# A change to a kernel

A Trainium2 kernel in raw Bass. Each change is traced through the code before it is run; then its result is given, and at the end why.

## The inputs

The reference program's inputs, by name, type and shape:

~~~text
x: float32 [32, 128, 128]
ctx_1024: float32 [32, 128, 128]
mask_1x1xSxS2_ik0: int32 [1, 1, 128, 128]
L0_attn_Wq: float32 [128, 128]
L0_attn_bq: float32 [128]
L0_attn_Wk: float32 [32, 128]
L0_attn_bk: float32 [32]
L0_attn_Wv: float32 [32, 128]
L0_attn_bv: float32 [32]
L0_attn_Wo: float32 [128, 128]
L0_attn_bo: float32 [128]
L0_xattn_w_q: float32 [128, 128]
L0_xattn_b_q: float32 [128]
L0_xattn_w_k: float32 [128, 128]
L0_xattn_b_k: float32 [128]
L0_xattn_w_v: float32 [128, 128]
L0_xattn_b_v: float32 [128]
L0_xattn_w_o: float32 [128, 128]
L0_xattn_b_o: float32 [128]
L0_ffn_sg_w: float32 [256, 128]
L0_ffn_su_w: float32 [256, 128]
L0_ffn_sd_w: float32 [128, 256]
L0_ffn_router_w: float32 [8, 128]
L0_ffn_routing_bias: float32 [8]
L0_ffn_wg: float32 [8, 256, 128]
L0_ffn_wu: float32 [8, 256, 128]
L0_ffn_wd: float32 [8, 128, 256]
L1_attn_Wq: float32 [1024, 128]
L1_attn_Wk: float32 [1024, 128]
L1_attn_Wv: float32 [1024, 128]
L1_attn_Wo: float32 [128, 1024]
L1_attn_rel_bias: float32 [32, 16]
L1_xattn_Wq: float32 [128, 128]
L1_xattn_bq: float32 [128]
L1_xattn_Wk: float32 [128, 128]
L1_xattn_bk: float32 [128]
L1_xattn_Wv: float32 [128, 128]
L1_xattn_bv: float32 [128]
L1_xattn_Wo: float32 [128, 128]
L1_xattn_bo: float32 [128]
L1_ffn_router_w: float32 [128, 8]
L1_ffn_w1: float32 [8, 128, 128]
L1_ffn_w2: float32 [8, 128, 128]
L1_ffn_shared_gate_up: float32 [128, 256]
L1_ffn_shared_down: float32 [128, 128]
L1_ffn_shared_gate_w: float32 [128, 1]
~~~

## The kernel

This version passes the check below. Parts that the changes do not touch are left out, as marked.

~~~python
from contextlib import ExitStack
from dataclasses import dataclass
from typing import Callable
import numpy as np
import concourse.bass as bass
from concourse import mybir
ALU = mybir.AluOpType
ACT = mybir.ActivationFunctionType
AX = mybir.AxisListType
F32 = mybir.dt.float32
F32R = mybir.dt.float32r
BF16 = mybir.dt.bfloat16
I32 = mybir.dt.int32
B, S, D = 32, 128, 128
H, HD = 16, 8
G = 2
# ... lines 17 to 51 left out
def need(engine, semaphore, value):
    if isinstance(value, int) and value <= 0:
        return
    engine.wait_ge(semaphore, value)
# ... lines 56 to 58 left out
class Semaphores:
# ... lines 60 to 75 left out
    def clear(self):
        with self.nc.Block() as block:
            @block.gpsimd
            def _(pool):
# ... lines 80 to 82 left out
class Stage:
    def __init__(self, semaphores, name):
        self.semaphores, self.name = semaphores, name
    def __call__(self, label):
        self.semaphores.made.append(self.semaphores.nc.alloc_semaphore(f"{self.name}_{label}"))
        return self.semaphores.made[-1]
    def keep(self, label):
        self.semaphores.kept.append(self.semaphores.nc.alloc_semaphore(f"{self.name}_{label}"))
        return self.semaphores.kept[-1]
# ... lines 92 to 128 left out
class Prepare:
# ... lines 130 to 142 left out
    def sources(self, found):
        return [(staging[:, cut], source[:, cut]) for staging, source, *_ in found for cut in self.cuts(source.shape[1])]
    def n_early(self):
        return sum(len(self.cuts(source.shape[1])) for _, source, *_ in self.splits[:self.LATE])
    def load(self, engine, step, of_steps, pieces, loaded):
        each = -(-len(pieces) // of_steps)
        for staging, source in pieces[step * each:(step + 1) * each]:
            engine.dma_start(staging, source).then_inc(loaded, 16)
    def spread_bias(self, engine, by_rel_stored):
        source, by_rel_dram, _ = self.by_rel
        copies = KVH * S // D
        engine.dma_start(by_rel_dram.ap().rearrange("h (p i) r -> (h p) i r", i=copies), source[:].unsqueeze(1).to_broadcast([D, copies, RELS])).then_inc(by_rel_stored, 16)
    def load_bias(self, sp, by_rel_stored, bias_loaded):
        _, by_rel_dram, bias = self.by_rel
        sp.wait_ge(by_rel_stored, 16)
        for h in range(KVH):
            sp.dma_start(bias[:, h % 2, h // 2, :], bass.AP(by_rel_dram, h * S * RELS + S - 1, [[RELS - 1, S], [1, S]])).then_inc(bias_loaded, 16)
        sp.wait_ge(bias_loaded, 16 * KVH)
    def take_hi(self, nc, act, i, early_loaded, late_loaded, hi_made):
# ... lines 162 to 165 left out
        whole, hi, _ = self.split_pieces()[i]
# ... lines 167 to 171 left out
    def fold(self, nc, pool, i, folds_loaded, fold_step):
        staging, _, halves, total, factor = self.folds[i]
# ... lines 174 to 182 left out
class Norm:
# ... lines 184 to 201 left out
    def finish(self, nc, pool, slot, batch, n, var_ready, count, finished, step=None, moments=None, var_eps=None):
        ring, these, plain = slice(slot, slot + n), bass.ds(batch, n), slice(0, n)
# ... lines 204 to 211 left out
    def normalise(self, nc, out, x_sb, batch):
        one = bass.ds(batch, 1)
# ... lines 214 to 216 left out
def row(x_sb, batch):
    return x_sb[:, bass.ds(batch, 1), :].rearrange("s a d -> s (a d)")
# ... lines 219 to 287 left out
def head_attention(nc, sem, name, x_sb, norm, ident, identb, QK, layers, mask, scale, prepare, opening, make_lead, staging, make_follow, handed):
    with ExitStack() as ctx:
        tiles = ExitStack()
        def sb(label, shape, dt=F32):
            return tiles.enter_context(nc.sbuf_tensor(f"{name}_{label}", shape, dt))
        def psum(label, shape, dt=F32):
            return tiles.enter_context(nc.psum_tensor(f"{name}_{label}", shape, dt))
# ... lines 295 to 301 left out
        NL = len(layers)
        NB_ALL, NG_ALL = NL * B, NL * NG
        kv_src = [source for _, source in layers]
# ... lines 305 to 307 left out
        xn = sb("xn", [S, G, D])
# ... lines 309 to 326 left out
        if masked:
            mask_in = sb("mask_in", [S, 2, S], I32)
            keep = sb("keep", [S, 2, S])
# ... lines 330 to 336 left out
        loaded, qk_loaded = [sem(f"loaded{i}") for i in range(NL)], [sem(f"qk_loaded{i}") for i in range(NL)]
# ... lines 338 to 352 left out
        qk_stored = [sem.keep(f"qk_stored{p}") for p in range(2)]
# ... lines 354 to 387 left out
        def normed(engine, group):
            engine.wait_ge(rstd_ready, norm.SLOTS // G + NG_ALL - NG + (group + 1) * MG // G)
# ... lines 390 to 413 left out
        def load_vo_weights(engine, i):
            w = layers[i][0]
            for dst, src in ((wv, w["v"]), (wo, w["o"]), (bv, w["bv"]), (bo, w["bo"])):
                engine.dma_start(dst[i][:], src).then_inc(loaded[i], 16)
        def sp_program(sp):
# ... lines 419 to 429 left out
            if masked:
                sp.dma_start(mask_in[:, 0, :], mask[0]).then_inc(loaded[0], 16)
                sp.dma_start(mask_in[:, 1, :], mask[1]).then_inc(loaded[0], 16)
# ... lines 433 to 435 left out
            def emit(t):
# ... lines 437 to 444 left out
                if t.has(-2 * LA, 2 * NG_ALL - 1 - 2 * LA):
# ... lines 446 to 454 left out
                    for lo, hi in WINDOWS:
                        n = (hi - lo) * HD
                        source = bass.AP(qk_dram[p], half * HH * GT, [[H * GT, n], [(PARTS + lo) * D * GT, 2], [1, HH * GT]])
# ... lines 458 to 460 left out
                if kv_src[to] is not None and t.k % 2 == 0 and t.has(-2 * FA, 2 * NG_ALL - 4 - 2 * FA):
# ... lines 462 to 466 left out
                    sp.dma_start(kvT[p][:], kv_src[to][:, bass.ds(t.group(GT, (FA + 1 - to * NG) * GT), GT)]).then_inc(kv_loaded[p], 16)
                if t.reg is None and prepare.splits and t.k in LATE_LOAD:
                    if t.k == LATE_LOAD[0]:
                        sp.wait_ge(prep_lo, Prepare.PIECES)
                    prepare.load(sp, LATE_LOAD.index(t.k), len(LATE_LOAD), prepare.late(), prep_late)
# ... lines 472 to 479 left out
        def pool_program(pool):
# ... lines 481 to 521 left out
            def emit(t):
# ... lines 523 to 525 left out
                if not even and t.has(1 - 2 * FA, 2 * NG_ALL - 1 - 2 * FA):
                    split(t)
                    of = layer_of(t, FA)
                    if t.k == 2 * (of * NG - FA) + 1:
                        pool.wait_ge(loaded[of], 16 * LOADS)
                    pool.wait_ge(xn_ready, t.group(1, FA + 1))
                    xg = x_sb[:, bass.ds(t.group(G, (FA - of * NG) * G), G), :]
# ... lines 533 to 553 left out
        def dve_program(dve):
# ... lines 555 to 559 left out
            def read_masks():
                nc.vector.memset(ones[:], 1.0).then_inc(mask_step, 1)
                dve.wait_ge(loaded[0], 16 * LOADS)
                nc.vector.tensor_scalar(keep[:], mask_in[:], 0.0, None, ALU.not_equal).then_inc(mask_step, 1)
                dve.wait_ge(mask_step, 2)
                nc.vector.tensor_reduce(row_any[:], keep[:, 0, :], AX.X, ALU.max).then_inc(mask_step, 1)
            def make_drops():
# ... lines 567 to 569 left out
                nc.vector.tensor_scalar(keep[:], keep[:], -1.0, 1e30, ALU.add, ALU.mult).then_inc(mask_step, 1)
                dve.wait_ge(mask_step, 6)
                nc.vector.tensor_scalar(drop_q[:], keep[:, 0, :], row_any[:, 0:1], None, ALU.mult).then_inc(mask_step, 1)
                nc.vector.tensor_tensor(drop_k[:], keep[:, 1, :], any_all[:], ALU.mult).then_inc(mask_step, 1)
                dve.wait_ge(mask_step, 8)
            def normalise(t):
# ... lines 576 to 583 left out
                for j in range(G):
                    last = norm.normalise(nc, xn[:, j, :], x_sb, t.group(G, (FA + 1 - layer_of(t, FA + 1) * NG) * G + j))
# ... lines 586 to 652 left out
        def act_program(act):
# ... lines 654 to 662 left out
            def emit(t):
# ... lines 664 to 702 left out
                if prev:
                    of = layer_at(t, -1)
                    if t.k == of * B + 1:
                        act.wait_ge(loaded[of], 16 * LOADS)
# ... lines 707 to 733 left out
        def pe_program(pe):
            if opening is not None:
                pe.wait_ge(opening.ident_step, 3)
            def count_masks():
                pe.wait_ge(mask_step, 3)
                nc.tensor.matmul(ps_xv[:, 0, 0:S], ones[:], keep[:, 1, :], start=True, stop=True).then_inc(mask_step, 1)
# ... lines 740 to 796 left out
            def transpose_x(t):
                pe.wait_ge(xn_ready, t.group(1, FA + 1))
                need(pe, v_ready, t.group(1, VA))
                for j in range(G):
                    last = nc.tensor.transpose(ps_xv[:, 0, j * S:(j + 1) * S], xn[:, j, :], ident[:])
# ... lines 802 to 814 left out
            def project_v(t):
                p, of = slot(t, VA), layer_of(t, VA)
                if t.k == 2 * (of * NG - VA):
                    pe.wait_ge(loaded[of], 16 * LOADS)
# ... lines 819 to 907 left out
def shared_heads(nc, sem, name, x_sb, norm, ident, folded, bias, ctx, bank_scores, bank_pT_v, bank_o, bank_xy, bank_k, bank_q):
    def sb(label, shape, dt=F32, side="left"):
        return ctx.enter_context(nc.sbuf_tensor(f"{name}_{label}", shape, dt, side=side))
    wq, wk, wv, wo = folded
    xn = sb("xn", [S, G, D], side="right")
# ... lines 913 to 951 left out
    def normalise(t):
        need(dve, xT_made, t.group(1, FG + 1))
        for j in range(G):
            last = norm.normalise(nc, xn[:, j, :], x_sb, t.group(G, (FG + 1) * G + j))
# ... lines 956 to 1023 left out
    def pe_step(t):
# ... lines 1025 to 1043 left out
        if front:
            pe.wait_ge(xn_ready, t.group(1, FG + 1))
            need(pe, x_done, t.batch(1, 0))
            for b in range(G):
                last = nc.tensor.transpose(ps_xy[:, b * S:(b + 1) * S], xn[:, b, :], ident[:])
# ... lines 1049 to 1085 left out
    def pe_early(front, part):
        if part == 0:
            pe.wait_ge(xn_ready, front + 1)
            need(pe, qk_ready, 2 * front)
            for b in range(G):
                last = nc.tensor.transpose(ps_k[:, 0, b * S:(b + 1) * S], xn[:, b, :], ident[:])
# ... lines 1092 to 1101 left out
MG = 4
NMG = B // MG
MT = MG * S
EXP = 8
SLOTS = 16
CHUNKS = (
    [(None, True)] * 2 + [(e, True) for e in range(EXP) for _ in range(2)],
# ... lines 1109 to 1142 left out
def experts(nc, sem, name, x_sb, norm, ident, QK, w, small, matrices, layer, out, ctx, normed, over):
# ... lines 1144 to 1147 left out
    n_up = sum(up for _, up in chunks)
# ... lines 1149 to 1152 left out
    def sb(label, shape, dt=F32, stack=ctx):
        return stack.enter_context(nc.sbuf_tensor(f"{name}_{label}", shape, dt))
# ... lines 1155 to 1162 left out
    cT_dram = nc.dram_tensor(f"{name}_cT_dram", (NMG, SLOTS, MG, S), F32).ap()
    share = [sb(f"share{p}", [128, rows, MG, S]) for p in range(2)]
    share_loaded = [sem(f"share_loaded{p}") for p in range(2)]
    def load_share(sp, p, group):
        sp.dma_start(share[p][:].rearrange("f e b t -> f (e b t)").unsqueeze(1),
                     cT_dram[bass.ds(group, 1), 0:rows, :, :].rearrange("g e b t -> g (e b t)").partition_broadcast(128)
# ... lines 1169 to 1171 left out
    xn = [spare[0][:, p].rearrange("s (a d) -> s a d", a=MG) for p in range(2)]
    xnT = [spare[1][:, p] for p in range(2)]
    combine = spare[2][:, 0].rearrange("s (g e b) -> s g e b", e=SLOTS, b=MG)
# ... lines 1175 to 1182 left out
    def psum(label, shape):
        return ctx.enter_context(nc.psum_tensor(f"{name}_{label}", shape, F32))
# ... lines 1185 to 1190 left out
    ps_tok = psum("ps_tok", [S, MG, D])
# ... lines 1192 to 1217 left out
    SECOND = {"logits": (0, 2), "squash": (0, 4), "find0": (0, 6), "mark0": (0, 8), "find1": (0, 9), "mark1": (0, 11), "write": (0, 12),
              "turn": (0, 14), "keep": (0, 15)} if sigmoid_top2 else {
              "logits": (0, 2), "squash": (0, 4), "find0": (0, 7), "mark0": (1, 0), "find1": (1, 2), "mark1": (1, 4), "write": (1, 5),
              "turn": (1, 7), "keep": (1, 8)}
    def second(t, c, stage):
        return t.reg is None and (t.k, c) == SECOND[stage]
    def half_of(h, n):
        return slice(h * n // 2, (h + 1) * n // 2)
# ... lines 1226 to 1233 left out
    def as_group(tile):
        return tile.rearrange("f (b t) -> f b t", b=MG)
# ... lines 1236 to 1238 left out
    def sp_rest(sp):
        def store_combine(h):
            sp.wait_ge(cT_ready, h + 1)
            sp.dma_start(cT_dram.rearrange("(q a) e b t -> (a e b) q t", a=2)[:, half_of(h, 4), :], combineT[:, half_of(h, 4), :]).then_inc(cT_stored, 16)
            sp.wait_ge(cT_stored, 16 * (h + 1))
        store_combine(0)
        for these, semaphore in ((slice(0, HEAD_ROWS), share_head), (slice(HEAD_ROWS, rows), share_loaded[0])):
            sp.dma_start(share[0][:, these].rearrange("f e b t -> f (e b t)").unsqueeze(1),
                         cT_dram[0:1, these, :, :].rearrange("g e b t -> g (e b t)").partition_broadcast(128)).then_inc(semaphore, 16)
        def emit(t):
# ... lines 1249 to 1258 left out
            if is_last and t.has(1, NMG):
                sp.wait_ge(x_added, t.batch(1, 1))
                apart(sp, t, turns_sp)
                these = bass.ds(t.batch(MG, -MG), MG)
# ... lines 1263 to 1266 left out
    def pool_front(pool, t):
        if t.k == -1:
            pool.sem_inc(xl_ready, 1)
        if t.has(0, NMG - 1):
            pool.wait_ge(xh_ready, t.batch(1, 2))
            tokens = bass.ds(t.batch(MT), MT)
            nc.gpsimd.tensor_tensor(xl[:, tokens], xnT[t.k % 2], xh[:, tokens].bitcast(F32), ALU.subtract).then_inc(xl_ready, 1)
    def pool_rest(pool):
        pool_front(pool, Turn(None, NMG - 1))
        over(pool)
        def emit(t):
            for c, (row, up) in enumerate(chunks):
                if not is_last and c in NORM_C and t.has(2, NMG + 1):
                    step = NORM_C.index(c)
# ... lines 1281 to 1283 left out
                    norm.finish(nc, pool, t.k % 2 * MG, t.batch(MG, -2 * MG), MG, var_ready, t.batch(1, -1), rstd_ready, step)
# ... lines 1285 to 1304 left out
    def dve_front(dve, t):
        if t.has(-1, NMG - 2):
            normed(dve, t.k + 1)
            need(dve, xT_made, t.batch(1, 0))
            for j in range(MG):
                last = norm.normalise(nc, xn[(t.k + 1) % 2][:, j, :], x_sb, t.batch(MG, MG + j))
# ... lines 1311 to 1319 left out
    def route_logits(dve, h):
        these = half_of(h, B)
# ... lines 1322 to 1328 left out
    def route_weigh(dve, h):
        these, gate = half_of(h, B), combine[:, half_of(h, NMG), EXP, :]
# ... lines 1331 to 1337 left out
    def route_find(dve, h, choice):
        these = half_of(h, B)
        source, top = (probs, others)[choice][:, these], best[:, choice, these]
# ... lines 1341 to 1343 left out
    def route_mark(dve, h, choice):
        these = half_of(h, B)
        mark = chosen[:, choice, these]
        did(nc.vector.tensor_reduce(place[:, these], hit[:, these], AX.X, ALU.max))
        did(nc.vector.tensor_tensor(mark, hit[:, these], per_token(place[:, these]), ALU.is_equal))
        if choice == 0:
            did(nc.vector.tensor_tensor(others[:, these], probs[:, these], mark, ALU.subtract))
            did(nc.vector.tensor_tensor(others[:, these], others[:, these], mark, ALU.subtract))
    def route_write(dve, h):
        these, groups = half_of(h, B), half_of(h, NMG)
        by_expert = combine[:, groups, 0:EXP, :].rearrange("s g e b -> s g b e")
        weight = probs[:, these].rearrange("s (g b) e -> s g b e", b=MG)
        did(nc.vector.tensor_tensor(hit[:, these], chosen[:, 0, these], chosen[:, 1, these], ALU.add))
        if sigmoid_top2:
# ... lines 1358 to 1360 left out
            factor = total[:, these].rearrange("s (g b) -> s g b", b=MG).unsqueeze(3).to_broadcast([S, NMG // 2, MG, EXP])
        else:
            factor = hit[:, these].rearrange("s (g b) e -> s g b e", b=MG)
# ... lines 1364 to 1377 left out
    def dve_rest(dve):
# ... lines 1379 to 1427 left out
        def emit(t):
            now, prev = t.has(0, NMG - 1), t.has(1, NMG)
            for c in range(C):
# ... lines 1431 to 1436 left out
                if prev and c == ADD_C:
                    dve.wait_ge(y_turned, t.batch(1, 1))
                    nc.vector.tensor_tensor(x_sb[:, bass.ds(t.batch(MG, -MG), MG), :], ps_tok[:], x_sb[:, bass.ds(t.batch(MG, -MG), MG), :],
                                            ALU.add).then_inc(x_added, 1)
                if not is_last and prev and c == ADD_C + 1:
                    dve.wait_ge(x_added, t.batch(1, 1))
                    apart(dve, t, turns_dve)
                    for j in range(MG):
                        last = norm.take_stats(nc, x_sb, (t.k - 1) % 2 * MG + j, t.batch(MG, j - MG))
                    last.then_inc(stats_taken, 1)
                if not is_last and prev and c == ADD_C + 2:
# ... lines 1448 to 1451 left out
                    for j in range(MG):
                        last = norm.aggregate(nc, (t.k - 1) % 2 * MG + j)
# ... lines 1454 to 1456 left out
    def act_front(act, t):
# ... lines 1458 to 1460 left out
        if t.has(0, NMG - 1):
# ... lines 1462 to 1465 left out
            nc.scalar.copy(xh[:, bass.ds(t.batch(MT), MT)], ps_xT[:, t.k % 2, :]).then_inc(xh_ready, 1)
    def route_squash(act, h):
        these = half_of(h, B)
# ... lines 1469 to 1472 left out
        else:
            nc.scalar.activation(probs[:, these], others[:, these], ACT.Exp)
            nc.scalar.activation(combine[:, half_of(h, NMG), EXP, :], logits[:, these, EXP].rearrange("s (g b) -> s g b", b=MG), ACT.Exp,
                                 scale=-1.0).then_inc(squashed, 1)
    def keep_combine(act, h):
        act.wait_ge(cT_made, h + 1)
        nc.scalar.copy(combineT[:, half_of(h, 4), :], ps_cT[:, half_of(h, 4), :]).then_inc(cT_ready, 1)
    def act_route(act):
        route_squash(act, 0)
    def act_rest(act):
# ... lines 1483 to 1500 left out
        def emit(t):
            now, prev = t.has(0, NMG - 1), t.has(1, NMG)
            for c in range(C):
# ... lines 1504 to 1515 left out
                if second(t, c, "keep"):
                    keep_combine(act, 1)
        pair_steps(act, emit, FIRST, LOOP_FROM, LOOP_TO, LAST)
    def pe_front(pe, t):
# ... lines 1520 to 1522 left out
        if t.has(0, NMG - 1):
# ... lines 1524 to 1527 left out
            for j in range(MG):
                last = nc.tensor.transpose(ps_xT[:, t.k % 2, j * S:(j + 1) * S], xn[t.k % 2][:, j, :], ident[:])
            last.then_inc(xT_made, 1)
        if t.has(1, NMG):
# ... lines 1532 to 1534 left out
            for j in range(MG):
                last = nc.tensor.matmul(ps_logits[:, bass.ds(t.batch(MG, j - MG), 1), :].rearrange("s a e -> s (a e)"),
                                        xnT[(t.k - 1) % 2][:, j * S:(j + 1) * S], router[:], start=True, stop=True)
            last.then_inc(logits_made, 1)
    def pe_rest(pe):
# ... lines 1540 to 1545 left out
        def first_products(t, c, group):
            k = (t.k + group) * C + c
            tokens_hi, tokens_lo = (v[:, bass.ds(t.batch(MT, group * MT), MT)] for v in (xh, xl))
# ... lines 1549 to 1567 left out
        def emit(t):
            now, prev = t.has(0, NMG - 1), t.has(1, NMG)
            for c in range(C):
# ... lines 1571 to 1578 left out
                if prev and c == TURN_C:
                    pe.wait_ge(y_copied, t.batch(1, 1))
                    need(pe, x_added, t.batch(1, 0))
                    for j in range(MG):
# ... lines 1583 to 1586 left out
                if second(t, c, "turn"):
                    turn_combine(1)
        def turn_combine(h):
            pe.wait_ge(combined, h + 1)
            for q in (2 * h, 2 * h + 1):
                last = nc.tensor.transpose(ps_cT[:, q, :], combine[:, 2 * q:2 * q + 2].rearrange("s g e b -> s (g e b)"), ident[:])
            last.then_inc(cT_made, 1)
        pe.wait_ge(xl_ready, 2)
        for c in range(EARLY):
            first_products(Turn(None, FIRST), c, 1)
        pe.wait_ge(xh_ready, NMG - 1)
        turn_combine(0)
        for c in range(EARLY, LAG):
            first_products(Turn(None, FIRST), c, 1)
        pe_front(pe, Turn(None, NMG - 1))
        pair_steps(pe, emit, FIRST + 1, LOOP_FROM, LOOP_TO, LAST)
    return Follow(sp_start, None, None, sp_rest, None, pool_front, pool_rest, dve_front, dve_logits, dve_choose, dve_combine, dve_rest,
                  act_front, act_route, act_rest, pe_front, pe_rest)
W = S
HALF_B = B // 2
CLEARS = 13
PER_HALF = (HALF_B * S * 2 + EXP * (W - 1)) // W
COUNTS = 16
F = 256
def sparse_experts(nc, sem, name, x_sb, norm, ident, QK, w, small, matrices, ctx, normed, over, blank, ahead):
    def sb(label, shape, dt=F32, stack=ctx):
        return stack.enter_context(nc.sbuf_tensor(f"{name}_{label}", shape, dt))
    def psum(label, shape):
        return ctx.enter_context(nc.psum_tensor(f"{name}_{label}", shape, F32))
    router, router_bias, rank = small
    gate_up_hi, gate_up_lo, down = matrices
    xh, xl = sb("xh", [D, B * S], F32R), sb("xl", [D, B * S], F32R)
    xnT = [sb(f"xnT{p}", [D, MT]) for p in range(2)]
    logits = sb("logits", [S, B, EXP])
    probs = sb("probs", [S, B, EXP])
    hit = sb("hit", [S, B, EXP])
    others = sb("others", [S, B, EXP])
    chosen = sb("chosen", [S, 2, B, EXP])
    total, place, best = sb("total", [S, B]), sb("place", [S, B]), sb("best", [S, 2, B])
    many = sb("many", [S, 2, HALF_B + 1, EXP], BF16)
    tables = sb("tables", [S, COUNTS + EXP * EXP + PER_HALF + S])
    before, ones = sb("before", [S, S], BF16), sb("ones", [S, S], BF16)
    above = tables[:, 0:COUNTS]
    earlier = tables[:, COUNTS:COUNTS + EXP * EXP].rearrange("s (e i) -> s e i", e=EXP)
    starts = tables[:, COUNTS + EXP * EXP:COUNTS + EXP * EXP + PER_HALF]
    spare = [q[:, 0].rearrange("r h t -> r (h t)").bitcast(F32).rearrange("r (p c) -> r p c", p=2) for q in QK]
    xn = [spare[g // 2][:, g % 2].rearrange("s (a d) -> s a d", a=MG) for g in range(NMG)]
    more = sb("more", [S, EXP, COUNTS])
    tiles = sb("tiles", [S, EXP])
    base_of = sb("base_of", [S, EXP, EXP])
    base = sb("base", [S, EXP])
    where = sb("where", [S, HALF_B, EXP])
    slot = sb("slot", [S, 2, HALF_B])
    index = sb("index", [S, 2, B], I32)
    weight = sb("weight", [S, 2, B])
    ended = sb("ended", [S, PER_HALF, EXP])
    tile_of = sb("tile_of", [S, PER_HALF])
    expert_of = sb("expert_of", [S, 2, PER_HALF], I32)
    act_out = [sb(f"act_out{p}", [S, F]) for p in range(3)]
    hidden = [sb(f"hidden{p}", [S, F]) for p in range(3)]
    hT_hi = [sb(f"hT_hi{p}", [128, F], F32R) for p in range(3)]
    hT_lo = [sb(f"hT_lo{p}", [128, F], F32R) for p in range(3)]
    xs = [sb(f"xs{p}", [S, D]) for p in range(RING)]
    rh = [sb(f"rh{p}", [D, W], F32R) for p in range(3)]
    rl = [sb(f"rl{p}", [D, W], F32R) for p in range(3)]
    y_sb = [sb(f"y_sb{p}", [S, D]) for p in range(RING)]
    GATHERS = 8
    gathered = [sb(f"gathered{p}", [S, D]) for p in range(GATHERS)]
    stats, moments, var_eps = sb("stats", [S, B, 6]), sb("moments", [S, B, 2]), sb("var_eps", [S, B])
    xs_dram = [nc.dram_tensor(f"{name}_xs_dram{h}", (PER_HALF * W, D), F32).ap() for h in range(2)]
    y_dram = [nc.dram_tensor(f"{name}_y_dram{h}", (PER_HALF * W, D), F32).ap() for h in range(2)]
    ps_y0 = psum("ps_y0", [S, MT])
    ps_xT = psum("ps_xT", [D, 2, MT])
    ps_gu = psum("ps_gu", [S, 2, 2 * F])
    ps_hT = psum("ps_hT", [128, 2, MT])
    ps_y1 = psum("ps_y1", [S, MT])
    ps_y = [ps_y1, ps_y0]
    ps_logits = ps_y0[:].rearrange("s (b e) -> s b e", e=SLOTS)
    ps_where = [ps_xT[:, h, 0:(HALF_B + 1) * EXP].rearrange("s (b e) -> s b e", e=EXP) for h in range(2)]
    small_loaded, preset, blanked, cleared = sem("small_loaded"), sem("preset"), sem("blanked"), sem("cleared")
    xn_ready, xT_made, xnT_ready, xh_ready, xl_ready = sem("xn_ready"), sem("xT_made"), sem("xnT_ready"), sem("xh_ready"), sem("xl_ready")
    logits_made, route_step, squashed, marked = sem("logits_made"), sem("route_step"), sem("squashed"), sem("marked")
    counted, placed, mapped = sem("counted"), sem("placed"), sem("mapped")
    scattered = [sem.keep(f"scattered{h}") for h in range(2)]
    xs_loaded = [sem(f"xs_loaded{p}") for p in range(RING)]
    rT_made, rh_ready, rl_ready = sem("rT_made"), sem("rh_ready"), sem("rl_ready")
    first_done, act_ready, hidden_ready, hT_made = sem("first_done"), sem("act_ready"), sem("hidden_ready"), sem("hT_made")
    hi_ready, lo_ready, last_done, half_added, y_out = sem("hi_ready"), sem("lo_ready"), sem("last_done"), sem("half_added"), sem("y_out")
    y_stored = [sem(f"y_stored{p}") for p in range(RING)]
    loaded = [sem.keep(f"gathered{p}") for p in range(GATHERS)]
    mixed, stats_taken, moments_ready, var_ready, rstd_ready = sem("mixed"), sem("stats_taken"), sem("moments_ready"), sem("var_ready"), sem("rstd_ready")
    SHARED = 32
    ROUTED = 2 * PER_HALF
    UNITS_ALL = B + ROUTED
    TURN_IN, LAG, TURN_H = 5, 3, 1
    FIRST, LAST = -LAG, UNITS_ALL
    SECOND = {"logits": 0, "squash": 1, "find0": 3, "mark0": 4, "find1": 5, "mark1": 6, "count": 7, "place": 8, "map": 10}
    MIX_FROM, MIX_EACH = SHARED + PER_HALF + 6, 2
    LEAD_UNIT, LEAD_ALONE, LEAD_MIX = UNITS_ALL - 13, -3, -2
    LEAD_TURNS = {B - 6: 3, B - 4: 5, B - 2: 7}
    LEAD_FRONT, ONE_TURN = (LEAD_UNIT, LEAD_UNIT + 6), LEAD_UNIT
    def routed(u):
        return SHARED <= u < SHARED + ROUTED
    def batch_of(u):
        return u if u < SHARED else u - ROUTED
    def unit_of(b):
        return b if b < SHARED else b + ROUTED
    def exists(u):
        return 0 <= u < UNITS_ALL
    def half_of(u):
        return (u - SHARED) // PER_HALF
    def xT_of(u):
        n = u - SHARED
        return ps_xT[:, 0 if u >= ONE_TURN else n % 2, 0:W]
    def rows_of(dram, u):
        j = (u - SHARED) % PER_HALF
        return dram[half_of(u)][j * W:(j + 1) * W]
    def stored_of(u):
        return (u - SHARED) // RING + 1
    def half(h, n):
        return slice(h * n // 2, (h + 1) * n // 2)
    def sp_start(sp):
        for dst, src in ((router, w["router"]), (router_bias, w["router_bias"]), (rank, w["rank"])):
            sp.dma_start(dst[:], src).then_inc(small_loaded, 16)
    def sp_tables(sp):
        sp.wait_ge(xnT_ready, 2)
        sp.dma_start(tables[:], w["tables"]).then_inc(small_loaded, 16)
    def pool_blank(pool):
        nc.gpsimd.memset(blank, 0.0).then_inc(blanked, 1)
    def sp_clear(sp, i):
        if i == 0:
            sp.wait_ge(blanked, 1)
        n = 6 * B
        for dram in xs_dram:
            to = dram.rearrange("(p r) d -> p (r d)", p=S).rearrange("p (k n) -> p k n", n=n)
            sp.dma_start(to[:, 2 * i:2 * i + 2, :], blank.unsqueeze(1).to_broadcast([S, 2, n])).then_inc(cleared, 16)
    def sp_rest(sp):
        over(sp)
        for u in range(SHARED - 8, UNITS_ALL + 1):
            n = u + 8
            if exists(n) and routed(n):
                sp.wait_ge(scattered[half_of(n)], 16 * 2 * HALF_B)
                need(sp, rT_made, n - SHARED - RING + 1)
                sp.dma_start(xs[n % RING][:], rows_of(xs_dram, n)).then_inc(xs_loaded[n % RING], 16)
            n = u - 1
            if exists(n) and routed(n):
                sp.wait_ge(y_out, n + 1)
                sp.dma_start(rows_of(y_dram, n), y_sb[n % RING][:]).then_inc(y_stored[n % RING], 16)
    def pool_front(pool, t):
        if t.k == -1:
            pool.sem_inc(xl_ready, 1)
        if t.has(0, NMG - 1):
            pool.wait_ge(xh_ready, t.batch(1, 2))
            tokens = bass.ds(t.batch(MT), MT)
            nc.gpsimd.tensor_tensor(xl[:, tokens], xnT[t.k % 2][:], xh[:, tokens].bitcast(F32), ALU.subtract).then_inc(xl_ready, 1)
    def pool_rest(pool):
        def finish(i):
            pool.wait_ge(moments_ready, norm.SLOTS * (i + 1))
            norm.finish(nc, pool, norm.SLOTS * i, norm.SLOTS * i, norm.SLOTS, var_ready, i + 1, rstd_ready, None, moments, var_eps)
        over(pool)
        ahead.lead.pool(At(None, ahead.steps()[0]))
        pool.wait_ge(cleared, 32 * CLEARS)
        for h in range(2):
            pool.wait_ge(placed, h + 1)
            pool.wait_ge(xn_ready, NMG // 2 * (h + 1))
# ... lines 1752 to 1760 stand in the diff
                last = max(u for u in range(SHARED, SHARED + (h + 1) * PER_HALF) if u % RING == p)
                pool.wait_ge(y_stored[p], 16 * stored_of(last))
            for b in range(h * HALF_B, (h + 1) * HALF_B):
                if b == h * HALF_B + 9:
# ... lines 1765 to 1775 stand in the diff
                finish(1)
        for k in range(max(LEAD_TURNS.values()) + 1, ahead.steps().stop):
            ahead.lead.pool(At(None, k))
        finish(3)
        pool.wait_ge(rstd_ready, 4)
    def dve_front(dve, t):
        if t.has(-1, NMG - 2):
            normed(dve, t.k + 1)
            for j in range(MG):
                last = norm.normalise(nc, xn[t.k + 1][:, j, :], x_sb, t.batch(MG, MG + j))
            last.then_inc(xn_ready, 1)
    step = 0
    def did(ins):
        nonlocal step
        step += 1
        ins.then_inc(route_step, 1)
        nc.vector.wait_ge(route_step, step)
    def per_token(v):
        return v.unsqueeze(2).to_broadcast([S, HALF_B, EXP])
    def route_logits(dve, h):
        these = half(h, B)
        dve.wait_ge(logits_made, 1 + (h + 1) * NMG // 2)
        nc.vector.tensor_tensor(logits[:, these], ps_logits[:, these, 0:EXP], router_bias[:, 0:EXP].unsqueeze(1).to_broadcast([S, HALF_B, EXP]),
                                ALU.add).then_inc(squashed, 1)
    def route_find(dve, h, choice):
        these = half(h, B)
        source, top = (probs, others)[choice][:, these], best[:, choice, these]
        if choice == 0:
            dve.wait_ge(squashed, 2 * h + 2)
        did(nc.vector.tensor_reduce(top, source, AX.X, ALU.max))
        did(nc.vector.tensor_tensor(hit[:, these], source, per_token(top), ALU.is_equal))
        did(nc.vector.tensor_tensor(hit[:, these], hit[:, these], rank[:].unsqueeze(1).to_broadcast([S, HALF_B, EXP]), ALU.mult))
    def route_mark(dve, h, choice):
        these = half(h, B)
        mark = chosen[:, choice, these]
        did(nc.vector.tensor_reduce(place[:, these], hit[:, these], AX.X, ALU.max))
        did(nc.vector.tensor_tensor(mark, hit[:, these], per_token(place[:, these]), ALU.is_equal))
        if choice == 0:
            did(nc.vector.tensor_tensor(others[:, these], probs[:, these], mark, ALU.subtract))
            did(nc.vector.tensor_tensor(others[:, these], others[:, these], mark, ALU.subtract))
    def route_count(dve, h):
        these = half(h, B)
        nc.vector.tensor_tensor(many[:, h, 0:HALF_B, :], chosen[:, 0, these], chosen[:, 1, these], ALU.add).then_inc(marked, 1)
    def route_place(dve, h):
        these = half(h, B)
        dve.wait_ge(counted, h + 1)
        if h == 0:
            dve.wait_ge(cleared, 32 * CLEARS)
        did(nc.vector.tensor_tensor(more[:], ps_where[h][:, HALF_B, :].unsqueeze(2).to_broadcast([S, EXP, COUNTS]),
                                    above.unsqueeze(1).to_broadcast([S, EXP, COUNTS]), ALU.is_gt))
        did(nc.vector.tensor_reduce(tiles[:], more[:], AX.X, ALU.add))
        did(nc.vector.tensor_tensor(base_of[:], tiles[:].unsqueeze(1).to_broadcast([S, EXP, EXP]), earlier, ALU.mult))
        did(nc.vector.tensor_reduce(base[:], base_of[:], AX.X, ALU.add))
        did(nc.vector.tensor_tensor(where[:], ps_where[h][:, 0:HALF_B, :], base[:].unsqueeze(1).to_broadcast([S, HALF_B, EXP]), ALU.add))
        for choice in range(2):
            did(nc.vector.tensor_tensor(hit[:, these], where[:], chosen[:, choice, these], ALU.mult))
            did(nc.vector.tensor_reduce(slot[:, choice], hit[:, these], AX.X, ALU.add))
        nc.vector.tensor_copy(index[:, :, these], slot[:]).then_inc(placed, 1)
    def route_map(dve, h):
        these = half(h, B)
        did(nc.vector.tensor_scalar(tiles[:], tiles[:], float(W), None, ALU.mult))
        did(nc.vector.tensor_tensor(base[:], base[:], tiles[:], ALU.add))
        did(nc.vector.tensor_tensor(ended[:], base[:].unsqueeze(1).to_broadcast([S, PER_HALF, EXP]),
                                    starts.unsqueeze(2).to_broadcast([S, PER_HALF, EXP]), ALU.is_le))
        did(nc.vector.tensor_reduce(tile_of[:], ended[:], AX.X, ALU.add))
        did(nc.vector.tensor_scalar(tile_of[:], tile_of[:], float(EXP - 1), None, ALU.min))
        nc.vector.tensor_scalar(expert_of[:, h, :], tile_of[:], 1.0, None, ALU.add).then_inc(mapped, 1)
        did(nc.vector.tensor_tensor(total[:, these], best[:, 0, these], best[:, 1, these], ALU.add))
        did(nc.vector.reciprocal(total[:, these], total[:, these]))
        did(nc.vector.tensor_tensor(weight[:, :, these], best[:, :, these], total[:, these].unsqueeze(1).to_broadcast([S, 2, HALF_B]), ALU.mult))
    def dve_logits(dve):
        nc.vector.memset(many[:], 0.0).then_inc(preset, 1)
        nc.vector.memset(ones[:], 1.0).then_inc(preset, 1)
        dve.wait_ge(small_loaded, 64)
        nc.vector.tensor_copy(before[:], tables[:, COUNTS + EXP * EXP + PER_HALF:]).then_inc(preset, 1)
        dve.wait_ge(preset, 3)
        route_logits(dve, 0)
    def dve_choose(dve):
        route_find(dve, 0, 0)
        route_mark(dve, 0, 0)
# ... lines 1856 to 1859 left out
    def dve_rest(dve):
# ... lines 1861 to 1886 left out
        def mix(b):
            dve.wait_ge(y_out, unit_of(b) + 1)
            for choice in range(2):
                n = 2 * b + choice
                dve.wait_ge(loaded[n % GATHERS], 16 * (n // GATHERS + 1))
                if choice == 1:
                    dve.wait_ge(mixed, n)
                nc.vector.scalar_tensor_tensor(row(x_sb, b), gathered[n % GATHERS][:], weight[:, choice, b:b + 1], row(x_sb, b), ALU.mult, ALU.add).then_inc(mixed, 1)
# ... lines 1895 to 1898 left out
        for u in range(FIRST, LAST + 1):
# ... lines 1900 to 1924 left out
            if (u - MIX_FROM) % MIX_EACH == 0 and 0 <= u - MIX_FROM < MIX_EACH * HALF_B:
# ... lines 1926 to 1932 left out
        for k in range(LEAD_ALONE, ahead.steps().stop):
# ... lines 1934 to 1936 left out
            if 0 <= k - LEAD_MIX < HALF_B:
                mix(HALF_B + k - LEAD_MIX)
        dve.wait_ge(moments_ready, B)
        dve.wait_ge(rstd_ready, 4)
    def act_front(act, t):
# ... lines 1942 to 1944 left out
        if t.has(0, NMG - 1):
# ... lines 1946 to 1949 left out
            nc.scalar.copy(xh[:, bass.ds(t.batch(MT), MT)], ps_xT[:, t.k % 2, :]).then_inc(xh_ready, 1)
# ... lines 1951 to 1988 left out
    def pe_front(pe, t):
# ... lines 1990 to 1992 left out
        if t.has(0, NMG - 1):
            pe.wait_ge(xn_ready, t.batch(1, 1))
            need(pe, xh_ready, t.batch(1, 0))
            for j in range(MG):
                last = nc.tensor.transpose(ps_xT[:, t.k % 2, j * S:(j + 1) * S], xn[t.k][:, j, :], ident[:])
            last.then_inc(xT_made, 1)
        if t.has(1, NMG):
# ... lines 2000 to 2002 left out
            for j in range(MG):
                last = nc.tensor.matmul(ps_logits[:, bass.ds(t.batch(MG, j - MG), 1), :].rearrange("s a e -> s (a e)"),
                                        xnT[(t.k - 1) % 2][:, j * S:(j + 1) * S], router[:], start=True, stop=True)
            last.then_inc(logits_made, 1)
    def pe_rest(pe):
        over(pe)
        expert = {}
        def first_products(u):
            if routed(u):
# ... lines 2012 to 2014 left out
                expert[u] = pe.value_load(expert_of[0:1, half_of(u), n % PER_HALF:n % PER_HALF + 1], min_val=1, max_val=EXP)
                high, low = (m[:, bass.ds(expert[u] * 4, 4), :].rearrange("d a f -> d (a f)") for m in (gate_up_hi, gate_up_lo))
                pe.wait_ge(rl_ready, n + 1)
                x_hi, x_lo = rh[n % 3][:], rl[n % 3][:]
            else:
                high, low = (m[:, 0:4, :].rearrange("d a f -> d (a f)") for m in (gate_up_hi, gate_up_lo))
                b = batch_of(u)
                pe.wait_ge(xl_ready, 2 + b // MG)
# ... lines 2023 to 2034 left out
        def last_products(u):
# ... lines 2036 to 2040 left out
            for c in range(2):
                at = bass.ds(expert[u] * 2 + c, 1) if routed(u) else slice(c, c + 1)
# ... lines 2043 to 2055 left out
        def count(h):
# ... lines 2057 to 2060 left out
            for b in range(HALF_B):
                last = nc.tensor.matmul(ps_where[h][:, b + 1:, :], ones[:], many[:, h, b, :].unsqueeze(1).to_broadcast([S, HALF_B - b, EXP]),
                                        start=False, stop=b == HALF_B - 1, skip_group_check=True)
# ... lines 2064 to 2089 left out
def decoder(nc, a, out):
    scale = HD ** -0.5
    with ExitStack() as ctx:
# ... lines 2093 to 2101 left out
        def heads(sem, name, layers, mask, prepare, opening, make_lead, staging, make_follow):
            names = ("q", "k", "v", "o", "bq", "bk", "bv", "bo")
            return head_attention(nc, sem, name, x_sb, norm, ident, identb, QK, [({c: a[f"{layer}_{c}"] for c in names}, kv) for layer, kv in layers],
                           mask, scale, prepare, opening, make_lead, staging, make_follow, None if make_lead is None else handed)
        def counts(layer):
            n = len(CHUNKS[layer])
            return {"gate": n, "up": sum(up for _, up in CHUNKS[layer]), "down": n}
        def matrices(stack, layer):
# ... lines 2110 to 2112 left out
            return [sb(stack, f"experts{layer}_{kind}_{part}", [128, n, 128], F32R)
                    for kind, n in counts(layer).items() for part in ("hi", "lo")]
        def splits(staging, layer, made):
# ... lines 2116 to 2123 left out
            return [(whole[i % Prepare.LATE][:, 0:n], a[f"experts{layer}_{kind}"], *made[2 * i:2 * i + 2])
                    for i, (kind, n) in enumerate(counts(layer).items())]
        def router_tiles(stack, layer):
            return [sb(stack, f"experts{layer}_{c}", [D, n]) for c, n in (("router", SLOTS), ("router_bias", SLOTS), ("rank", EXP))]
        def mixture(sem, layer, small, made):
            name = f"experts{layer}"
            def follow(stack, normed, over, blank):
                w = {c: a[f"{name}_{c}"] for c in ("router", "router_bias", "rank")}
# ... lines 2132 to 2136 left out
        with ExitStack() as shared:
            folded = [sb(shared, f"shared1_{c}", [D, FEAT]) for c in "qkvo"]
            with ExitStack() as first:
                made = matrices(first, 0)
                small = router_tiles(first, 0)
                with ExitStack() as staging:
                    by_rel = sb(staging, "by_rel", [D, RELS])
                    by_rel_dram = nc.dram_tensor("by_rel_dram", (KVH, S, RELS), F32)
# ... lines 2145 to 2164 left out
        with nc.Block() as block:
            @block.sync
            def _(sp):
# ... lines 2168 to 2172 left out
            def _(pool):
# ... lines 2174 to 2180 left out
            def _(dve):
# ... lines 2182 to 2185 left out
            def _(act):
# ... lines 2187 to 2190 left out
            def _(pe):
# ... lines 2192 to 2270 left out
~~~

## The check

Each version is built for the chip and then run in the instruction-level simulator with its race detector on. The run must end, and the outputs must be finite and agree with the reference within bounds. A version can fail by a data race, a semaphore race, a deadlock, NaN or inf, wrong values, a read of memory that it has not written, or a refusal by the build. The simulator fills memory that was never written with NaN and refuses most reads of bytes that still belong to an earlier tile.

## Change 1, to the kernel above

~~~diff
--- before.py
+++ after.py
@@ -1667,7 +1667,7 @@
     xn_ready, xT_made, xnT_ready, xh_ready, xl_ready = sem("xn_ready"), sem("xT_made"), sem("xnT_ready"), sem("xh_ready"), sem("xl_ready")
     logits_made, route_step, squashed, marked = sem("logits_made"), sem("route_step"), sem("squashed"), sem("marked")
     counted, placed, mapped = sem("counted"), sem("placed"), sem("mapped")
-    scattered = [sem.keep(f"scattered{h}") for h in range(2)]
+    scattered = [[sem.keep(f"scattered{h}_{choice}") for choice in range(2)] for h in range(2)]
     xs_loaded = [sem(f"xs_loaded{p}") for p in range(RING)]
     rT_made, rh_ready, rl_ready = sem("rT_made"), sem("rh_ready"), sem("rl_ready")
     first_done, act_ready, hidden_ready, hT_made = sem("first_done"), sem("act_ready"), sem("hidden_ready"), sem("hT_made")
@@ -1725,7 +1725,8 @@
         for u in range(SHARED - 8, UNITS_ALL + 1):
             n = u + 8
             if exists(n) and routed(n):
-                sp.wait_ge(scattered[half_of(n)], 16 * 2 * HALF_B)
+                for choice in range(2):
+                    sp.wait_ge(scattered[half_of(n)][choice], 16 * HALF_B)
                 need(sp, rT_made, n - SHARED - RING + 1)
                 sp.dma_start(xs[n % RING][:], rows_of(xs_dram, n)).then_inc(xs_loaded[n % RING], 16)
             n = u - 1
@@ -1752,10 +1753,9 @@
             for b in range(h * HALF_B, (h + 1) * HALF_B):
                 if b == 2:
                     pool_front(pool, Turn(None, NMG - 1))
-                if b > h * HALF_B:
-                    pool.wait_ge(scattered[h], 16 * 2 * (b - h * HALF_B))
                 for choice in range(2):
-                    pool.indirect_dma_start(xs_dram[h], bass.IndirectOffsetOnAxis(index[:, choice, b:b + 1], 0), xn[b // MG][:, b % MG, :], None).then_inc(scattered[h], 16)
+                    need(pool, scattered[h][choice], 16 * (b - h * HALF_B))
+                    pool.indirect_dma_start(xs_dram[h], bass.IndirectOffsetOnAxis(index[:, choice, b:b + 1], 0), xn[b // MG][:, b % MG, :], None).then_inc(scattered[h][choice], 16)
         for h in range(2):
             for p in range(RING):
                 last = max(u for u in range(SHARED, SHARED + (h + 1) * PER_HALF) if u % RING == p)
@@ -1765,11 +1765,10 @@
                     finish(2 * h)
                 if b in LEAD_TURNS:
                     ahead.lead.pool(At(None, LEAD_TURNS[b]))
-                for n in range(2 * b - 2, 2 * b):
-                    if n >= 0:
-                        pool.wait_ge(loaded[n % GATHERS], 16 * (n // GATHERS + 1))
                 for choice in range(2):
                     n = 2 * b + choice
+                    if n >= 2:
+                        pool.wait_ge(loaded[(n - 2) % GATHERS], 16 * ((n - 2) // GATHERS + 1))
                     need(pool, mixed, n - GATHERS + 1)
                     pool.indirect_dma_start(gathered[n % GATHERS][:], None, y_dram[h], bass.IndirectOffsetOnAxis(index[:, choice, b:b + 1], 0)).then_inc(loaded[n % GATHERS], 16)
             if h == 0:
~~~

### Trace

1. The diff, hunk by hunk.
   - Declaration: `scattered` goes from two kept semaphores to a 2 by 2 nest, `scattered{h}_{choice}`, made through `sem.keep`.
   - `sp_rest`: one wait for `16 * 2 * HALF_B` = 512 becomes two waits for `16 * HALF_B` = 256, ahead of the load from `xs_dram`.
   - `pool_rest`, scatter: the wait for both scatters of batch b-1 becomes a wait per choice. Each scatter increments its own semaphore.
   - `pool_rest`, gather: the wait for gathers 2b-2 and 2b-1 before the pair becomes a wait for gather n-2 before gather n. The buffers are `gathered[n % 8]`, the semaphores `loaded[n % 8]`.

2. Scatter counts by hand, h = 0. For b=0, `need(pool, scattered[0][choice], 0)` returns without a wait, so both choices issue. At b=1, choice 0 waits for `scattered[0][0]` >= 16 and issues, then choice 1 waits for `scattered[0][1]` >= 16. At b=8 each waits for 128. At b=15 each waits for 240, and the last increment brings each to 256. For h = 1, b=16 gives 0 again and b=31 gives 240, ending at 256. Every waited value is one that the increments reach.

3. Could a wait be met by a mixture of increments? The Trainium skill (DMA: Bandwidth & Descriptors) warns that two DMAs in flight on one semaphore can fill each other's count. Here the scatter of batch b on `scattered[h][choice]` issues only after the same semaphore shows 16·(b - 16h), so all earlier scatters on it are complete. One DMA per semaphore is in flight. The value 16·k can come only from k finished DMAs.

4. Which scatters are newly concurrent? Before, (b, 0) and (b, 1) overlapped. Now (b, 1) and (b+1, 0) may overlap too. Both write `xs_dram[h]`, and completion order on the Pool queue gives nothing. Do they name the same row? `index` comes from `where`, which is `ps_where` plus `base` per expert. `count` accumulates with `ones` times `many[:, h, b]` into columns `b + 1:`, so batch b+1 starts past every token of batch b for each expert. The bases come from `tiles` times `earlier`, giving each expert its own region. The part that separates tokens inside a batch is in left-out lines, but that part served the (b, 0) and (b, 1) overlap already. Between batches the printed prefix keeps rows distinct, so the new overlap writes disjoint rows.

5. Could the detector take an indirect write as the whole `xs_dram[h]`? In the kernel above, (b, 0) and (b, 1) had no wait between them and passed, so a whole-tensor view would have flagged them. The rows from step 4 are what count.

6. Number in flight at the change of half. At b=16 nothing is waited for on `scattered[1]`, so the last two of half 0 may be open beside the first two of half 1: four. The old code skipped its wait at `b > h * HALF_B` in the same place, also four. Elsewhere the maximum is two in both versions, so pressure on the SWDGE rings does not grow.

7. The reader of `xs_dram`. For units of half 0, SP waits for both `scattered[0][0]` and `scattered[0][1]` at 256, which is all 32 scatters. For half 1 it takes the other pair. `half_of(n)` gives 0 or 1. The load stays behind every write of its half, exactly as 512 did.

8. Clears and sources. `pool.wait_ge(cleared, 32 * CLEARS)` stands before the scatter loop, and `placed` and `xn_ready` are waited for per half, all untouched. `pool_front` at b=2 kept its place before the scatter waits; its `xl` subtraction depends on `xh_ready` and nothing from the scatters. The source `xn` lives in `QK` space. What overwrites it later is in left-out lines. On Pool, after the loop, gathers wait for `y_stored`, which follows the SP loads and so all scatters of that half; that chain has both choices in it.

9. Gathers by hand. n=0 and n=1 have no `loaded` wait. n=2 waits for `loaded[0]` >= 16, n=3 for `loaded[1]` >= 16. n=8 waits for `loaded[6]` >= 16 and `mixed` >= 1; n=9 for `loaded[7]` >= 16 and `mixed` >= 2. n=10 waits for `loaded[0]` >= 32. The middle trip n=32 (b=16) waits for `loaded[6]` at 16·(30 // 8 + 1) = 64. The last, n=63, waits for `loaded[5]` at 16·(61 // 8 + 1) = 128 and `mixed` >= 56. Each is the full count of gather n-2.

10. Is slot reuse still closed? Gather n overwrites `gathered[n % 8]`, last read by mix n-8. `need(pool, mixed, n - GATHERS + 1)` demands n-7 mixes, which includes mix n-8. Mixes count in order, since choice 1 does `dve.wait_ge(mixed, n)`. The same wait implies that DVE has passed its `loaded` wait for n-8, so the new increment is ordered after that wait. Pool's own wait on that semaphore was taken at n-6. No semaphore race appears.

11. Can the moved gather wait make a cycle? Gather n waits for a gather issued two earlier, which waits for no later Pool work. For n=2b+1 the wait for 2b-1 now sits after the issue of gather 2b, so that issue is only earlier. The LEAD turns and `finish(2 * h)` keep their positions. The SP waits depend on scatters issued before Pool reaches any `y_stored` wait. No cycle.

12. The removed joint waits: did they cover anything else? The old gather wait at b made both 2b-2 and 2b-1 complete before gather 2b. Gather 2b writes slot 2b % 8, while 2b-1 has another slot and another semaphore. Both only read `y_dram[h]`, and `y_stored` guards those reads. Nothing depended on it.

13. Build matters. The labels `scattered0_0` to `scattered1_1` are distinct from the others. Two more kept semaphores count against the 256 on the core, of which some are reserved; the total and the clearing code are in left-out lines. Any unprinted use of `scattered[h]` as a single semaphore would fail, but none is shown. The operands of the two indirect DMAs are unchanged.

14. Weighing. No printed line yields a fault. The riskiest new access is the scatter (b+1, 0) into `xs_dram[h]` while (b, 1) is open, and the distinct rows from `ps_where[h][:, b + 1:, :]` close it; SP's two waits at 256 close the read. What remains is the semaphore budget. The forecast is a pass.

Verdict before the run: it passes the check (chance of passing: 88 in 100).

### Result

The version passed the check. It also gave the right result on a Trainium2 chip.

## Why change 1 passed

A near version failed with a semaphore race:

~~~text
SemaphoreRace: Pool (I-2682) waits for semaphore $194 experts0_scattered0 >= 16, which can be met by Pool (I-2676) (incremented it to 16) and also by Pool (I-2679) (incremented it to 32): on hardware the wait may pass after either.
~~~

From that version to this one:

~~~diff
--- before.py
+++ after.py
@@ -1668,5 +1668,5 @@
     logits_made, route_step, squashed, marked = sem("logits_made"), sem("route_step"), sem("squashed"), sem("marked")
     counted, placed, mapped = sem("counted"), sem("placed"), sem("mapped")
-    scattered = [sem.keep(f"scattered{h}") for h in range(2)]
+    scattered = [[sem.keep(f"scattered{h}_{choice}") for choice in range(2)] for h in range(2)]
     xs_loaded = [sem(f"xs_loaded{p}") for p in range(RING)]
     rT_made, rh_ready, rl_ready = sem("rT_made"), sem("rh_ready"), sem("rl_ready")
@@ -1726,5 +1726,6 @@
             n = u + 8
             if exists(n) and routed(n):
-                sp.wait_ge(scattered[half_of(n)], 16 * 2 * HALF_B)
+                for choice in range(2):
+                    sp.wait_ge(scattered[half_of(n)][choice], 16 * HALF_B)
                 need(sp, rT_made, n - SHARED - RING + 1)
                 sp.dma_start(xs[n % RING][:], rows_of(xs_dram, n)).then_inc(xs_loaded[n % RING], 16)
@@ -1754,7 +1755,6 @@
                     pool_front(pool, Turn(None, NMG - 1))
                 for choice in range(2):
-                    sent = 2 * (b - h * HALF_B) + choice
-                    need(pool, scattered[h], 16 * (sent - 1))
-                    pool.indirect_dma_start(xs_dram[h], bass.IndirectOffsetOnAxis(index[:, choice, b:b + 1], 0), xn[b // MG][:, b % MG, :], None).then_inc(scattered[h], 16)
+                    need(pool, scattered[h][choice], 16 * (b - h * HALF_B))
+                    pool.indirect_dma_start(xs_dram[h], bass.IndirectOffsetOnAxis(index[:, choice, b:b + 1], 0), xn[b // MG][:, b % MG, :], None).then_inc(scattered[h][choice], 16)
         for h in range(2):
             for p in range(RING):
~~~

The place most easily broken is the Pool scatter loop, which now keeps two indirect DMAs open and waits on one of them. `need(pool, scattered[h][choice], 16 * (b - h * HALF_B))` waits on the semaphore that only the same choice increments, so at most one DMA per semaphore is open and 16·k means exactly k finished.

The near version used one `scattered[h]` and waited for `16 * (sent - 1)`. At `sent` = 0 and 1, `need` returns without waiting, so both scatters are in flight. At `sent` = 2, I-2682 waits for 16, and either I-2676 or I-2679 may supply it, as the message says. The wait did not name one scatter.

The rule comes from the message. The DMA page agrees: DMAs in flight on one semaphore can fill each other's count. The kernel before the change also had two open on `scattered[h]`, but it waited for `16 * 2 * (b - h * HALF_B)`, the sum of everything issued, which no subset can reach. SP's single wait for 512 was a full sum too. It is now 256 on each of two semaphores, still all 32 scatters. Whether the near version would corrupt rows on a chip was not run.

The trace in hindsight. The forecast was right. Step 3 decided it: "One DMA per semaphore is in flight", which is exactly what the near version lacked. Steps 2 and 7 recount correctly: 240 at the last trip, 256 at the end, 32 scatters per half. Steps 9 and 10 hold as well: `loaded[5]` at 128 and `mixed` >= 56 for n=63. Step 10 gives only part of its reason: the choice 1 wait orders the odd mixes, while the even ones are ordered by a wait on `mixed` in left-out lines of `mix`. Step 4 leaned on left-out lines for rows within a batch, step 8 for what overwrites `xn`, and step 13 for the semaphore total and the clearing code. The pass settles the build and semaphore budget, and shows no race in the checked run; the chip run gave the right result.

To carry over. When a wait behind several in-flight DMAs is loosened to let one stay open, check that the waited value is the full sum issued on that semaphore before the wait, or that every increment it does not count is ordered after the wait or after the increments it counts, as when the semaphore has only one DMA in flight.
